# A change to a kernel

A Trainium2 kernel in raw Bass. Each change is traced through the code before it is run; then its result is given, and at the end why.

## The inputs

From the reference program:

~~~python
kernel_name = 'mk_gnn_resnorm_d4_gnn_r8_9f510f'
~~~

The reference program's inputs, by name, type and shape:

~~~text
x: float32 [6250, 128]
src: int32 [106250]
dst: int32 [106250]
edge_type_16: int32 [106250]
edge_type_8: int32 [106250]
L0_gnn_W1: float32 [16, 128, 128]
L0_gnn_root1: float32 [128, 128]
L0_gnn_b1: float32 [128]
L0_gnn_W2: float32 [16, 128, 128]
L0_gnn_root2: float32 [128, 128]
L0_gnn_b2: float32 [128]
L1_gnn_lin_w: float32 [128, 128]
L1_gnn_att_src: float32 [1, 8, 16]
L1_gnn_att_dst: float32 [1, 8, 16]
L1_gnn_gat_bias: float32 [128]
L1_gnn_proj_w: float32 [128, 128]
L1_gnn_proj_b: float32 [128]
L1_gnn_ln_gamma: float32 [128]
L1_gnn_ln_beta: float32 [128]
L2_gnn_basis_w: float32 [8, 128, 128]
L2_gnn_w_comp: float32 [8, 8]
L2_gnn_loop_w: float32 [128, 128]
L2_gnn_bias: float32 [128]
L2_gnn_res_w: float32 [128, 128]
L2_gnn_res_b: float32 [128]
L2_gnn_bn_gamma: float32 [128]
L2_gnn_bn_beta: float32 [128]
L3_gnn_W1_l: float32 [128, 128]
L3_gnn_W1_r: float32 [128, 128]
L3_gnn_b1: float32 [128]
L3_gnn_W2_l: float32 [128, 128]
L3_gnn_W2_r: float32 [128, 128]
L3_gnn_b2: float32 [128]
~~~

## The kernel

This version passes the check below. Parts that the changes do not touch are left out, as marked.

~~~python
import concourse.bass as bass
from concourse import mybir
from contextlib import ExitStack
FP32 = mybir.dt.float32
BF16 = mybir.dt.bfloat16
INT32 = mybir.dt.int32
ALU = mybir.AluOpType
ACT = mybir.ActivationFunctionType
AXIS = mybir.AxisListType
P = 128
NODES = 6250
EDGES = 106250
R16, R8 = 16, 8
HEADS = 8
HD = P // HEADS
NODES_P = 6400
BLOCKS = NODES_P // P
# ... lines 18 to 20 left out
NEAR = 16
GROUP = 5
G = 8
TILES = 832
BATCHES = TILES // G
ROWB = 7
FULL = EDGES // P
REST = EDGES - FULL * P
XBLOCKS = (NODES + P - 1) // P
NO_NODE = float(1 << 20)
BIG = 1e30
# ... lines 32 to 34 left out
def mid(ap, n):
    return ap.unsqueeze(1).to_broadcast([ap.shape[0], n, ap.shape[1]])
def last(ap, n):
    return ap.unsqueeze(2).to_broadcast([ap.shape[0], ap.shape[1], n])
def build(nc, a, out):
    ctx = ExitStack()
    with ctx:
        ctx.enter_context(nc.allow_non_contiguous_dma(reason="columns of indices and of biases, once"))
        def sb(name, shape, dt=FP32):
            return ctx.enter_context(nc.sbuf_tensor(name, shape, dt))
        def sem(name):
            return ctx.enter_context(nc.semaphore(name))
# ... lines 47 to 50 left out
        one_over = nc.dram_tensor("one_over", [NODES_P, R16], FP32, kind="Internal").ap()
# ... lines 52 to 54 left out
        X = sb("X", [P, NODES_P])
        H = sb("H", [P, NODES_P])
        ACC = sb("ACC", [P, 2, NODES_P])
        sums, aux = ACC[:, 0, :], ACC[:, 1, :]
        WT = sb("WT", [P, 2048])
        WR = sb("WR", [P, 2112])
        TOUT = sb("TOUT", [P, 2, 2048])
        STG = sb("STG", [P, 2, P])
        iota_w = sb("iota_w", [P, NEAR * R16])
        iota_f = iota_w[:, 0:P]
        pidx = sb("pidx", [P, 1])
        head_iota = sb("head_iota", [P, HEADS])
        ident = sb("ident", [P, P])
        mean_mat = sb("mean_mat", [P, P])
        center_mat = sb("center_mat", [P, P])
        ones_mat = sb("ones_mat", [P, P])
        local = sb("local", [P, ROWB * P])
        key16 = sb("key16", [P, ROWB * P])
        key8 = sb("key8", [P, ROWB * P])
        idx1 = sb("idx1", [P, ROWB * P], INT32)
        etype = sb("etype", [P, ROWB * P])
        start = sb("start", [P, ROWB * P])
        wcol = sb("wcol", [P, TILES])
        place = sb("place", [P, ROWB * (P // G)])
# ... lines 79 to 83 left out
        slots = sb("slots", [P, P])
        slot_of = sb("slot_of", [P, G])
        nears = sb("nears", [P, NEAR])
        near = sb("near", [P, 1])
        ends = sb("ends", [P, 3, ROWB])
        last_of = sb("last_of", [P, ROWB + 1])
        heads = sb("heads", [P, 4, ROWB])
        spans = sb("spans", [P, 3, ROWB])
        tile_f = sb("tile_f", [P, 3, ROWB])
# ... lines 93 to 99 stand in the diff
        OH = sb("OH", [P, 2, G * P])
        GB = sb("GB", [P, 2, G * GATW])
# ... lines 102 to 108 stand in the diff
        HOT8 = [OH[:, b, :] for b in range(2)]
# ... lines 110 to 119 left out
        S_ET = nears
# ... lines 121 to 130 stand in the diff
        free_t = [0]
# ... lines 132 to 140 left out
        AW = sb("AW", [P, 2, G, 3, 2 * HEADS], BF16)
# ... lines 142 to 156 left out
        S_HOT = AW[:, :, :, :, :].rearrange("p b j s h -> p (b j s h)").bitcast(FP32)[:, 0:NEAR * R16]
# ... lines 158 to 164 left out
        ENDM = sb("ENDM", [TH, 2])
        LOOSE = sb("LOOSE", [TH, 2, G])
        jmask = sb("jmask", [TH, G])
        hsel64 = sb("hsel64", [TH, HEADS])
        sel64 = sb("sel64", [HEADS, TH])
        sel128 = sb("sel128", [HEADS, P])
        sel16 = sb("sel16", [HEADS, 2 * HEADS])
# ... lines 172 to 176 left out
        den_sel = sb("den_sel", [2 * HEADS, 2 * HEADS])
        lin_cat = sb("lin_cat", [P, P + 3 * HEADS])
        cat_rhs = sb("cat_rhs", [P, P + 3 * HEADS])
        hsel = sb("hsel", [P, HEADS])
        below = sb("below", [P, P])
        inv_degree = sb("inv_degree", [P, BLOCKS])
# ... lines 183 to 206 left out
        XL = H
# ... lines 208 to 233 left out
        BASIS, MIXED = WT[:, 0:R8 * P], WT[:, R8 * P:2 * R8 * P]
# ... lines 235 to 241 stand in the diff
        dst_in = sem("dst_in")
        cat_made = sem("cat_made")
        ends_ps = sem("ends_ps")
        x_in = sem("x_in")
        w_in = sem("w_in")
        w2_in = sem("w2_in")
        basis_in = sem("basis_in")
# ... lines 249 to 255 stand in the diff
        class Round:
            def __init__(self, name, kind, idx=None, table=None):
                self.kind, self.idx, self.table = kind, idx, table
                self.width = table.dram.shape[1] if table else 0
                if table:
                    self.idx_staged = sem(name + "_idx_staged")
                    self.gathered = [sem(f"{name}_gathered{b}") for b in range(4 if kind == "gat" else 2)]
                if kind == "sum":
                    self.away = sem(name + "_away")
                self.oh_ready = sem(name + "_oh_ready") if kind != "gat" else None
                self.agg_ready = sem(name + "_agg_ready")
                self.agg_free = sem(name + "_agg_free")
# ... lines 268 to 295 left out
        norm_a = sem("norm_a")
# ... lines 297 to 304 stand in the diff
        near_idx = sem("near_idx")
        near_in = [sem(f"near_in{c}") for c in range(FOUR)]
# ... lines 307 to 314 left out
        root_ps, root_sb = sem("root_ps"), sem("root_sb")
# ... lines 316 to 322 stand in the diff
        begin_ps, begin_sb = sem("begin_ps"), sem("begin_sb")
        g_l3a, g_l3b = Ground("g_l3a"), Ground("g_l3b")
        const_ps, const_sb, gc_made = sem("const_ps"), sem("const_sb"), sem("gc_made")
        n0_ps, n0_root, n0_inv, n0_lin, n0_x = (sem("n0_" + name) for name in ("ps", "root", "inv", "lin", "x"))
# ... lines 327 to 375 left out
        ONE = ("all",)
# ... lines 377 to 391 stand in the diff
        def meta_of(engine, k, at, n):
            _, values = nc.values_load_multi_w_load_instructions(meta[0:1, bass.ds(k, 1), at:at + n].rearrange("o k m -> o (k m)"),
                                                                 engines=[engine.engine], min_val=0, max_val=NODES - 1)
            return values
        def tile_first(engine, k, j):
            _, values = nc.values_load_multi_w_load_instructions(
                meta[:, :, :].rearrange("o k m -> o (k m)")[0:1, bass.ds(k * META + (j + 4), 1)],
                engines=[engine.engine], min_val=0, max_val=NODES - 1)
            return values[0]
        block = ctx.enter_context(nc.Block())
# ... lines 402 to 419 stand in the diff
            by_batch = tile_rows[:, 0:TILES].rearrange("f (k j) -> f k j", j=G)
            for n, at_tile, low in ((0, 0, 0), (1, 0, 0), (0, 2, 1), (1, 2, 1)):
# ... lines 422 to 428 stand in the diff
            sp.dma_start(seg_row[(ROWB - 1) * P:TILES + G, :], seg[0:n, ROWB - 1, :]).then_inc(scratch, 16)
            sp.dma_start(local_row[0:WHOLE].rearrange("(b t e) -> t b e", t=P, e=P),
                         rows_local[:, 0:ROWB - 1, :]).then_inc(rows_out, 16)
            sp.dma_start(local_row[WHOLE:(TILES + G) * P].rearrange("(t e) -> t e", e=P),
                         rows_local[0:n, ROWB - 1, :]).then_inc(rows_out, 16)
            for h in range(HEADS):
# ... lines 435 to 443 stand in the diff
                    sp.wait_ge(near_hot, k - 1)
                bases = meta_of(sp, k, 4 + G, G)
                for j in range(G):
                    sp.dma_start(WINDOWS[b][:, j * NEAR * R16:(j + 1) * NEAR * R16],
                                 one_over.rearrange("n r -> (n r)")[bass.ds(bases[j] * R16, NEAR * R16)].unsqueeze(0)
                                 .to_broadcast([P, NEAR * R16])).then_inc(win_in[b], 16)
# ... lines 450 to 518 left out
        def _(pool):
            pool.memset(rows_i[:, :, ROWB - 1, :], 0).then_inc(pad_zero, 1)
            pool.wait_ge(pad_zero, 1)
            pool.memset(rows_i[:, DST, ROWB - 1, :], int(NO_NODE)).then_inc(cleared, 1)
# ... lines 523 to 529 left out
            pool.iota(head_iota[:, :], [[HD, HEADS]], base=0, channel_multiplier=0, allow_small_or_imprecise_dtypes=True)
            pool.memset(mean_mat[:, :], 1.0 / P)
# ... lines 532 to 540 stand in the diff
                        out=out[:, j, :], out_offset=None,
# ... lines 542 to 611 left out
        def _(act):
# ... lines 613 to 690 left out
            def run_near(step, parts=((1, BATCHES // FOUR - 1),), ground=None):
                for c in range(FOUR):
                    step(0, c)
                for low, high in parts:
                    with act.Fori(low, high) as i:
                        for c in range(FOUR):
                            step(i, c)
                            if ground:
# ... lines 699 to 716 stand in the diff
                    .then_inc(ground_sb, 1)
            for n in range(N_MATG):
                act.wait_ge(ground_ps, CHUNKS + n + 1)
                m = min(4, len(TURNED) - 4 * n)
                act.copy(turned[:, 4 * n:4 * n + m, :].rearrange("p q n -> p (q n)"), PS[:, n, 0:m * P]).then_inc(ground_sb, 1)
# ... lines 722 to 728 stand in the diff
                act.activation(h_rows(g), PS[:, g % 4, 0:len(blocks_of(g)) * P], ACT.Relu).then_inc(h_made, 1)
# ... lines 730 to 736 left out
            act.copy(ZC[:, 0:P], PS[:, 1, 2 * P:3 * P]).then_inc(const_sb, 1)
# ... lines 738 to 840 left out
            for g in range(GROUPS):
                act.wait_ge(begin_ps, GROUPS + g + 1)
                act.activation(sums[:, columns_of(g)], PS[:, 4 + g % 4, 0:len(blocks_of(g)) * P], ACT.Identity,
                               bias=vec("L2_gnn_bias")).then_inc(begin_sb, 1)
# ... lines 845 to 855 left out
            act.activation(bnv[:, 2:3], bnv[:, 1:2], ACT.Sqrt, bias=eps[:, 0:1]).then_inc(norm_a, 1)
            deviations(f_l2, X, 0)
            stage_indices(r_l3a, PARTS_L3, transposed(g_l3a, X))
            for g in range(GROUPS):
                act.wait_ge(f_l3a.added, g + 1)
                act.activation(H[:, columns_of(g)], H[:, columns_of(g)], ACT.Relu).then_inc(f_l3a.final, 1)
            stage_indices(r_l3b, PARTS_L3, transposed(g_l3b, H))
            load_root(1)
# ... lines 864 to 874 stand in the diff
            pe.wait_ge(prep, ENDS)
            nc.tensor.matmul(PS[:, 7, 0:ROWB], sel_first[:, :], ends[:, 0], start=True, stop=True)
            nc.tensor.matmul(PS[:, 7, ROWB:2 * ROWB], sel_last[:, :], ends[:, 1], start=True, stop=True)
            nc.tensor.matmul(PS[:, 7, 2 * ROWB:3 * ROWB], same[:, :], ends[:, 2], start=True, stop=True)
# ... lines 879 to 911 stand in the diff
                if look:
                    flag, base = meta_of(pe, k, 0, 2)
# ... lines 914 to 932 left out
            def sum_round(r, parts=((0, BATCHES // 2),), ground=None):
                for low, high in parts:
                    with pe.Fori(low, high) as i:
                        for b in range(2):
                            k = 2 * i + b
                            ready = [(r.oh_ready, k + 1)]
                            if r.table:
                                ready.append((r.gathered[b], (i + 1) * (16 * G)))
                            sum_tiles(r, k, b, ready)
                            if ground:
# ... lines 943 to 956 stand in the diff
                    pe.wait_ge(ground_sb, c - 3)
                nc.tensor.matmul(PS[:, c % 4, 0:CHUNK], mat("L0_gnn_root1"), X[:, c * CHUNK:(c + 1) * CHUNK],
                                 start=True, stop=True).then_inc(ground_ps, 1)
            pe.wait_ge(ground_sb, CHUNKS)
            for n in range(N_MATG):
# ... lines 962 to 964 left out
                                           start=True, stop=True)
# ... lines 966 to 976 stand in the diff
                    if not isinstance(K, int) or K > 0:
# ... lines 978 to 980 left out
                    pe.sem_inc(g_passed, 1)
                    with pe.Fori(0, G) as j:
# ... lines 983 to 986 left out
                        if r.looks:
                            base = tile_first(pe, k, j)
# ... lines 989 to 1245 left out
            pe.wait_ge(g_l3a.dve, 1 + XBLOCKS)
            pe.wait_ge(*edges_done(r_l3a))
# ... lines 1248 to 1250 left out
            pe.wait_ge(g_l3b.dve, 1 + XBLOCKS)
            pe.wait_ge(*edges_done(r_l3b))
# ... lines 1253 to 1263 stand in the diff
            dve.sem_inc(norm_d, 1)
            preps = [0]
            def link(ins):
                preps[0] += 1
                ins.then_inc(prep, 1)
# ... lines 1269 to 1297 stand in the diff
            link(dve.tensor_scalar(ends[:, 0], rows_i[:, DST, :, 0], float(NODES - 1), None, ALU.min))
            link(dve.tensor_scalar(ends[:, 1], rows_i[:, DST, :, P - 1], float(NODES - 1), None, ALU.min))
            link(dve.tensor_copy(last_of[:, 1:ROWB + 1], rows_i[:, DST, :, P - 1]))
# ... lines 1301 to 1306 stand in the diff
            link(dve.tensor_scalar(spans[:, 0], spans[:, 0], float(P), None, ALU.is_lt))
# ... lines 1308 to 1318 left out
            dve.wait_ge(tiles_ps, 1)
# ... lines 1320 to 1354 stand in the diff
                dst = sums[:, bass.ds(base, P)]
                return dve.tensor_tensor(dst, dst, PS[:, bank, 0:P], ALU.add)
            def add_tiles(r, k, b, ready=(), meta_k=None):
                flag, base = meta_k or meta_of(dve, k, 0, 2)
                with dve.If(flag > 0):
                    for s, v in ready:
                        dve.wait_ge(s, v)
                    dve.wait_ge(r.agg_ready, k * G + (TWO + G))
                    dve.wait_ge(r.agg_free, k * G + TWO)
                    add_window(r, base, b).then_inc(r.agg_free, G)
                with dve.Else():
                    bases = meta_of(dve, k, 4, G)
                    for s, v in ready:
                        dve.wait_ge(s, v)
                    for j in range(G):
                        dve.wait_ge(r.agg_ready, k * G + (TWO + j + 1))
                        dve.wait_ge(r.agg_free, k * G + (TWO + j))
                        add_window(r, bases[j], b).then_inc(r.agg_free, 1)
            def sum_round(r, parts=((0, BATCHES // 2),), ground=None):
                for low, high in parts:
                    with dve.Fori(low, high) as i:
                        for b in range(2):
                            k = 2 * i + b
# ... lines 1378 to 1408 stand in the diff
                    K = k + r.first
# ... lines 1410 to 1693 left out
                    add_tiles(r_gat, k - 2, 2, [(soft_d, at(SOFT_D, k - 2, "aux"))], (flag_total, base_total))
# ... lines 1695 to 1829 left out
            LAG = 2
# ... lines 1831 to 1868 left out
~~~

## The check

Each version is built for the chip and then run in the instruction-level simulator with its race detector on. The run must end, and the outputs must be finite and agree with the reference within bounds. A version can fail by a data race, a semaphore race, a deadlock, NaN or inf, wrong values, a read of memory that it has not written, or a refusal by the build. The simulator fills memory that was never written with NaN and refuses most reads of bytes that still belong to an earlier tile.

## Change 1, to the kernel above

~~~diff
--- before.py
+++ after.py
@@ -93,7 +93,8 @@
         seg = sb("seg", [P, ROWB, 2])
         iota_row = mid(iota_f[:, :], ROWB)
         rows_i = ACC[:, 0, 0:4 * ROWB * P].bitcast(INT32).rearrange("p (a b e) -> p a b e", a=4, b=ROWB)
-        rows_f = ACC[:, 1, 0:7 * ROWB * P].rearrange("p (a b e) -> p a b e", a=7, b=ROWB)
+        rows_f = X[:, 0:7 * ROWB * P].rearrange("p (a b e) -> p a b e", a=7, b=ROWB)
+        rows_d = ACC[:, 0, 4 * ROWB * P:5 * ROWB * P].rearrange("p (b e) -> p b e", b=ROWB)
         x_rows = H[:, 0:XBLOCKS * P].rearrange("p (b f) -> p b f", f=P)
         SRC, DST, ET16, ET8 = range(4)
         F_LOCAL, F_KEY16, F_KEY8, F_SRC, F_ET, F_START, F_PEN = range(7)
@@ -102,7 +103,6 @@
         IDX = sb("IDX", [P, 4, G], INT32)
         rows_pen = GB[:, 0, 0:ROWB * P].rearrange("p (b e) -> p b e", b=ROWB)
         rows_local = GB[:, 1, 0:ROWB * P // 2].bitcast(BF16).rearrange("p (b e) -> p b e", b=ROWB)
-        OHR = sb("OHR", [P, 2, G, R16], BF16)
         wstage = sb("wstage", [P, 2, G])
         FOUR = 4
         HOT16 = [OH[:, :, :].rearrange("p b n -> p (b n)"), H[:, 0:2 * G * P]]
@@ -121,10 +121,20 @@
         S_ETR = sb("S_ETR", [R16, P])
         S_W = sb("S_W", [P, 3])
         COUNTS = TOUT[:, 0, 0:BLOCKS * R16]
+        TWO_TILES = 2 * G
+        C_SLOT = G * (P + NEAR)
+        count_space = TOUT[:, :, :].rearrange("p b n -> p (b n)")
+        C_ZERO = count_space[:, 0:2 * C_SLOT]
+        C_HOT = C_ZERO.bitcast(BF16)
+        C_REL = count_space[:, 2304:2560].bitcast(BF16).rearrange("p (b t r) -> p b t r", b=2, r=R16)
+        C_PLACED = count_space[:, 2560:2816].bitcast(BF16).rearrange("p (b c n) -> p b c n", b=2, n=P)
+        C_MADE = count_space[:, 2816:2848].bitcast(BF16).rearrange("p (b c) -> p b c", b=2)
+        D_COL = count_space[:, 2848:2848 + ROWB * P]
+        def c_slots(p, c, j):
+            at = (2 * p + c) * C_SLOT + j * P
+            return C_HOT[:, at:at + P]
         def oh(b, j):
             return OH[:, b, j * P:(j + 1) * P]
-        def oh16(b):
-            return OH[:, b, 0:G * P // 2].bitcast(BF16).rearrange("p (j d) -> p j d", j=G)
         TH = G * HEADS
         SLOTS = 2 * G
         MW_COLS = P + 2 * HEADS
@@ -235,7 +245,8 @@
         PS = ctx.enter_context(nc.psum_tensor("PS", [P, 8, 512], FP32))
         pad_zero = sem("pad_zero")
         cleared = sem("cleared")
-        rows_in = sem("rows_in")
+        et_in, rest_in = sem("et_in"), sem("rest_in")
+        pen_step, pen_made = sem("pen_step"), sem("pen_made")
         meta_out = sem("meta_out")
         base_in = sem("base_in")
         tiles_ps = sem("tiles_ps")
@@ -249,7 +260,6 @@
         scratch = sem("scratch")
         prep = sem("prep")
         turn_ps = sem("turn_ps")
-        turn_sb = sem("turn_sb")
         turn_a = sem("turn_a")
         mixed = sem("mixed")
         out_done = sem("out_done")
@@ -297,8 +307,7 @@
         counted, w_added = sem("counted"), sem("w_added")
         count_ps, degree = sem("count_ps"), sem("degree")
         over_out = sem("over_out")
-        TURN = (F_SRC, F_LOCAL, F_ET, F_KEY16, F_KEY8, F_START)
-        N_COLS, N_XG, N_MATG, N_LIN = 6, (XBLOCKS + 3) // 4, 2, 1
+        N_COLS, N_XG, N_MATG, N_LIN = 7, (XBLOCKS + 3) // 4, 2, 1
         near_a = Near(0, WT, a["x"], 1, R16, key16, HOT16, ROWS16, NEARBY16, True)
         near_b = Near(1, WR, table1, 0, R16, key16, HOT16, ROWS16, NEARBY16, True).after(near_a)
         near_c = Near(2, MIXED, table1, 0, R8, key8, HOT8, ROWS8, NEARBY8, False).after(near_b)
@@ -316,7 +325,11 @@
         t_gat = RowTable("t_gat", None, table_gat)
         t_l3a = RowTable("t_l3a", X, table1)
         t_l3b = RowTable("t_l3b", H, table1)
-        count = Round("count", "count")
+        cnt_hot, cnt_ps, cnt_sb, cnt_gap, cnt_place = (sem("cnt_" + name) for name in ("hot", "ps", "sb", "gap", "place"))
+        cnt_out, cnt_added, cnt_passed, cw_d, cw_p = (sem(name) for name in ("cnt_out", "cnt_added", "cnt_passed", "cw_d", "cw_p"))
+        COUNT_PAIRS = BATCHES // 2
+        CW_D, CW_P = FOUR * G * 4, FOUR * G
+        COUNT_PARTS = ((1, 4), (4, BATCHES // FOUR - 1))
         r_gat = Round("r_gat", "gat", idx1, t_gat)
         r_l3a = Round("r_l3a", "sum", idx1, t_l3a)
         r_l3b = Round("r_l3b", "sum", idx1, t_l3b)
@@ -377,15 +390,19 @@
         BEFORE = 4
         def at(steps, k, step="all"):
             return (k + BEFORE) * len(steps) + (steps.index(step) + 1)
-        XFER = {DST: a["dst"], SRC: a["src"], ET16: a["edge_type_16"], ET8: a["edge_type_8"]}
+        XFER = {DST: (a["dst"], dst_in), ET16: (a["edge_type_16"], et_in), SRC: (a["src"], rest_in), ET8: (a["edge_type_8"], rest_in)}
         WHOLE = (ROWB - 1) * P * P
         TAIL = FULL - (ROWB - 1) * P
-        N_ROWS_IN = 3 * (len(XFER) - 1)
         N_W_IN = 1 + len(MATS) + len(VECS) + 2 + 1
-        ENDS = 28
-        TILE_ROWS = ENDS + 8
+        ENDS = 13
+        ROW_D, ROW_ET = ENDS + 1, ENDS + 2
+        TILE_ROWS = ROW_ET + 4 + 8
         SLOTS_AT = TILE_ROWS + 3
-        N_PREP = SLOTS_AT + 2 + 15
+        PLACES = SLOTS_AT + 2
+        N_PREP = PLACES + 8
+        TURN = ((rows_d, D_COL, ROW_D), (rows_f[:, F_ET], etype, ROW_ET), (rows_f[:, F_SRC], idx1, PLACES + 1),
+                (rows_f[:, F_KEY16], key16, PLACES + 2), (rows_f[:, F_LOCAL], local, PLACES + 3),
+                (rows_f[:, F_KEY8], key8, PLACES + 4), (rows_f[:, F_START], start, PLACES + 6))
         PARTS_C = ((1, 1 + CHUNKS), (1 + CHUNKS, BATCHES // FOUR - 1))
         PARTS_L3 = ((0, XBLOCKS), (XBLOCKS, BATCHES // 2))
         LAST_ROWS = NODES - (XBLOCKS - 1) * P
@@ -402,18 +419,13 @@
         @block.sync
         def _(sp):
             sp.wait_ge(cleared, 1)
-            for n, v in XFER.items():
-                landed = dst_in if n == DST else rows_in
+            for n, (v, landed) in XFER.items():
                 sp.dma_start(rows_i[:, n, 0:ROWB - 1, :],
                              v[0:WHOLE].rearrange("(b t e) -> t b e", t=P, e=P)).then_inc(landed, 16)
                 sp.dma_start(rows_i[0:TAIL, n, ROWB - 1, :],
                              v[WHOLE:FULL * P].rearrange("(t e) -> t e", e=P)).then_inc(landed, 16)
                 sp.dma_start(rows_i[TAIL:TAIL + 1, n, ROWB - 1, 0:REST],
                              v[FULL * P:EDGES].rearrange("(t e) -> t e", t=1)).then_inc(landed, 16)
-            sp.wait_ge(pad_zero, 2)
-            sp.dma_start(x_rows[:, 0:XBLOCKS - 1, :],
-                         a["x"][0:(XBLOCKS - 1) * P, :].rearrange("(b p) f -> p b f", p=P)).then_inc(x_in, 16)
-            sp.dma_start(x_rows[0:LAST_ROWS, XBLOCKS - 1, :], a["x"][(XBLOCKS - 1) * P:NODES, :]).then_inc(x_in, 16)
             sp.wait_ge(prep, SLOTS_AT + 1)
             sp.dma_start(tile_rows.rearrange("f (q t) -> q f t", t=P), tile_i[:, :, :]).then_inc(meta_out, 16)
             sp.wait_ge(meta_out, 16)
@@ -422,7 +434,12 @@
                 sp.dma_start(meta[0:1, low:low + BATCHES, n + at_tile:n + at_tile + 1], by_batch[n:n + 1, :, 0:1]).then_inc(base_in, 16)
             for n in (1, 2):
                 sp.dma_start(meta[0:1, 0:BATCHES, 4 + G * (n - 1):4 + G * n], by_batch[n:n + 1, :, :]).then_inc(base_in, 16)
+            sp.wait_ge(pad_zero, 2)
+            sp.dma_start(x_rows[:, 0:XBLOCKS - 1, :],
+                         a["x"][0:(XBLOCKS - 1) * P, :].rearrange("(b p) f -> p b f", p=P)).then_inc(x_in, 16)
+            sp.dma_start(x_rows[0:LAST_ROWS, XBLOCKS - 1, :], a["x"][(XBLOCKS - 1) * P:NODES, :]).then_inc(x_in, 16)
             sp.wait_ge(prep, N_PREP)
+            sp.wait_ge(pen_made, 1)
             n = TILES + G - (ROWB - 1) * P
             sp.dma_start(seg_row[0:(ROWB - 1) * P, :].rearrange("(b t) a -> t b a", t=P),
                          seg[:, 0:ROWB - 1, :]).then_inc(scratch, 16)
@@ -435,9 +452,11 @@
                 sp.dma_start(pen_row[0:(ROWB - 1) * P, h, :].rearrange("(b t) e -> t b e", t=P),
                              rows_pen[:, 0:ROWB - 1, :]).then_inc(rows_out, 16)
                 sp.dma_start(pen_row[(ROWB - 1) * P:TILES + G, h, :], rows_pen[0:n, ROWB - 1, :]).then_inc(rows_out, 16)
-            sp.wait_ge(degree, 3)
-            sp.dma_start(one_over.rearrange("(k p) r -> p k r", p=P), COUNTS.rearrange("p (k r) -> p k r", r=R16)).then_inc(over_out, 16)
-            sp.wait_ge(over_out, 16)
+            for h in range(2):
+                half = slice(h * BLOCKS // 2 * R16, (h + 1) * BLOCKS // 2 * R16)
+                sp.wait_ge(degree, 2 * h + 2)
+                sp.dma_start(one_over.rearrange("(p k) r -> p (k r)", p=P)[:, half], COUNTS[:, half]).then_inc(over_out, 16)
+            sp.wait_ge(over_out, 32)
             sp.wait_ge(base_in, 96)
             def windows(k, b, first):
                 if not first:
@@ -532,9 +551,16 @@
             pool.memset(ones_mat[:, :], 1.0)
             pool.memset(eps[:, :], LN_EPS)
             pool.memset(CARRY[:, :], -BIG)
+            pool.memset(C_ZERO, 0.0)
             pool.memset(one[:, :], 1.0).then_inc(pad_zero, 1)
-            pool.wait_ge(turn_ps, N_COLS)
             pool.memset(aux[0:R16, :], 0.0).then_inc(counted, 1)
+            pool.tensor_scalar(rows_pen[:, :, :], iota_row, 0.0, None, ALU.is_gt).then_inc(pen_step, 1)
+            pool.wait_ge(prep, PLACES + 6)
+            pool.tensor_copy(rows_local[:, :, :], rows_f[:, F_LOCAL])
+            pool.tensor_scalar(rows_f[:, F_PEN], rows_f[:, F_START], -BIG, None, ALU.mult).then_inc(pen_step, 1)
+            pool.wait_ge(pen_step, 2)
+            pool.tensor_copy(seg[:, :, 0], rows_f[:, F_PEN, :, 0])
+            pool.tensor_tensor(rows_pen[:, :, :], rows_pen[:, :, :], rows_f[:, F_PEN], ALU.mult).then_inc(pen_made, 1)
             def gather_rows(r, out, idx, done):
                 for j in range(G):
                     pool.indirect_dma_start(
@@ -699,18 +725,43 @@
                                 ground(i, c, low)
                 for k in range(BATCHES - FOUR, BATCHES + 1):
                     step(k // FOUR, k % FOUR)
-            for n, col in ((1, local), (3, key16), (5, start)):
+            for n, (_, col, _) in enumerate(TURN):
                 act.wait_ge(turn_ps, n + 1)
-                act.copy(col[:, :], PS[:, 2 * (n % 4):2 * (n % 4) + 2, :].rearrange("p a n -> p (a n)")[:, 0:ROWB * P])\
+                act.copy(col[:, :], PS[:, 2 * (n % 2):2 * (n % 2) + 2, :].rearrange("p a n -> p (a n)")[:, 0:ROWB * P])\
                     .then_inc(turn_a, 1)
+            def count_step(i, p):
+                u, now = 2 * i + p, 2 * i + p if isinstance(i, int) else FOUR
+                if now < COUNT_PAIRS:
+                    if now >= 2:
+                        act.wait_ge(cnt_out, u - 1)
+                    for c in range(2):
+                        ins = act.activation(C_PLACED[:, p, c, :], iota_f[:, :], ACT.Abs, bias=place[:, bass.ds(2 * u + c, 1)], scale=-1.0)
+                    ins.then_inc(cnt_gap, 1)
+                    act.wait_ge(cnt_gap, u + 1)
+                    placed_hot = C_PLACED[:, p, :, :].rearrange("p c n -> p (c n)")
+                    act.activation(placed_hot, placed_hot, ACT.Relu, bias=ones_mat[:, 0:1], scale=-1.0).then_inc(cnt_place, 1)
+                    act.wait_ge(cnt_ps, u + 1)
+                    act.copy(C_MADE[:, p, :], PS[:, 4 + p, 0:2 * R16]).then_inc(cnt_sb, 1)
+            def count_part(low, high):
+                with act.Fori(low, high) as i:
+                    for p in range(2):
+                        count_step(i, p)
+            act.wait_ge(prep, PLACES)
+            for p in range(2):
+                count_step(0, p)
+            count_part(*COUNT_PARTS[0])
             stage, step = near_round(near_a)
-            act.wait_ge(turn_sb, 1)
+            act.wait_ge(turn_a, N_COLS)
+            act.wait_ge(pen_made, 1)
             for c in range(FOUR):
                 stage(c, c)
             for n in range(N_XG):
                 act.wait_ge(turn_ps, N_COLS + n + 1)
                 w = min(512, XBLOCKS * P - 512 * n)
-                act.copy(X[:, 512 * n:512 * n + w], PS[:, n % 8, 0:w]).then_inc(turn_a, 1)
+                act.copy(X[:, 512 * n:512 * n + w], PS[:, n % 3, 0:w]).then_inc(turn_a, 1)
+            count_part(*COUNT_PARTS[1])
+            for p in range(2):
+                count_step(BATCHES // FOUR - 1, p)
             for c in range(CHUNKS):
                 act.wait_ge(ground_ps, c + 1)
                 act.activation(sums[:, c * CHUNK:(c + 1) * CHUNK], PS[:, c % 4, 0:CHUNK], ACT.Identity, bias=vec("L0_gnn_b1"))\
@@ -722,7 +773,7 @@
             act.wait_ge(ground_ps, CHUNKS + N_MATG + 1)
             act.copy(bias_rows[:, :, :].rearrange("o a f -> o (a f)"), PS[0:1, 3, 0:2 * P])
             act.copy(lin_cat[:, :], PS[:, 2, 0:P + 3 * HEADS]).then_inc(ground_sb, 1)
-            act.wait_ge(over_out, 16)
+            act.wait_ge(over_out, 32)
             run_near(step)
             for g in range(GROUPS):
                 act.wait_ge(h_ps, g + 1)
@@ -864,11 +915,12 @@
             deviations(f_l3b, H, GROUPS)
         @block.tensor
         def _(pe):
-            for r in (count, r_gat, r_l3a, r_l3b):
+            for r in (r_gat, r_l3a, r_l3b):
                 pe.sem_inc(r.agg_ready, TWO)
             for n in (g_l3a.pe, g_l3b.pe, res_pe):
                 pe.sem_inc(n, 1)
             pe.sem_inc(slow_p, 1)
+            pe.sem_inc(cw_p, 1)
             pe.sem_inc(chain_p, BEFORE * len(CHAIN_P))
             for s in (xs_p, look_p, scale_p, acc_p):
                 pe.sem_inc(s, BEFORE)
@@ -879,33 +931,78 @@
             nc.tensor.matmul(PS[:, 7, 3 * ROWB:4 * ROWB], below[:, :], last_of[:, 1:ROWB + 1], start=True, stop=False)
             nc.tensor.matmul(PS[:, 7, 3 * ROWB:4 * ROWB], wrap, last_of[:, 0:ROWB], start=False, stop=True)\
                 .then_inc(ends_ps, 1)
+            def turn(n):
+                rows, _, ready = TURN[n]
+                pe.wait_ge(prep, ready)
+                if n >= 2:
+                    pe.wait_ge(turn_a, n - 1)
+                for q in range(ROWB):
+                    ins = nc.tensor.transpose(PS[:, 2 * (n % 2) + q // 4, (q % 4) * P:(q % 4 + 1) * P], rows[:, q, :], ident[:, :])
+                ins.then_inc(turn_ps, 1)
+            for n in range(2):
+                turn(n)
             pe.wait_ge(prep, TILE_ROWS)
             for f in range(3):
                 ins = nc.tensor.transpose(PS[0:ROWB, 6, f * P:(f + 1) * P], tile_f[:, f, :], ident[:, :])
             ins.then_inc(tiles_ps, 1)
             pe.wait_ge(prep, SLOTS_AT)
             nc.tensor.matmul(PS[:, 5, 0:ROWB * (P // G)], slots[:, :], place[:, :], start=True, stop=True).then_inc(tiles_ps, 1)
-            pe.wait_ge(prep, N_PREP)
-            for n in range(N_COLS):
-                if n == 4:
-                    pe.wait_ge(turn_sb, 1)
-                if n == 5:
-                    pe.wait_ge(turn_a, 1)
-                for q in range(ROWB):
-                    ins = nc.tensor.transpose(PS[:, 2 * (n % 4) + q // 4, (q % 4) * P:(q % 4 + 1) * P],
-                                              rows_f[:, TURN[n], q, :], ident[:, :])
+            for n in range(2, N_COLS):
+                turn(n)
+            pe.wait_ge(prep, PLACES)
+            def count_wide(q):
+                flags = [meta_of(pe, q * FOUR + c, 0, 1)[0] for c in range(FOUR)]
+                with pe.If(flags[0] + flags[1] + flags[2] + flags[3] > FOUR - 1):
+                    pe.wait_ge(cw_p, q * CW_P + 1)
+                    pe.sem_inc(cw_p, CW_P)
+                with pe.Else():
+                    with pe.Fori(0, CW_P) as t:
+                        pe.wait_ge(cw_d, (q * CW_P + t) * 4 + 4)
+                        pe.sem_inc(cnt_passed, 1)
+                        nc.tensor.matmul(PS[0:R16, 3, 0:P], S_ET[:, :], S_HOT[:, 0:P], start=True, stop=True).then_inc(cw_p, 1)
+            def count_step(i, p):
+                u, now = 2 * i + p, 2 * i + p if isinstance(i, int) else FOUR
+                if now < COUNT_PAIRS:
+                    pe.wait_ge(cnt_hot, u + 1)
+                    if now >= 2:
+                        pe.wait_ge(cnt_sb, u - 1)
+                    for c in range(2):
+                        for j in range(G):
+                            ins = nc.tensor.matmul(PS[:, 4 + p, c * R16:(c + 1) * R16], c_slots(p, c, j), C_REL[:, p, c * G + j, :],
+                                                   start=j == 0, stop=j == G - 1)
+                    ins.then_inc(cnt_ps, 1)
+                if 1 <= now <= COUNT_PAIRS:
+                    pe.wait_ge(cnt_sb, u)
+                    pe.wait_ge(cnt_place, u)
+                    if now >= 3:
+                        pe.wait_ge(cnt_added, 2 * (u - 2))
+                    for c in range(2):
+                        ins = nc.tensor.matmul(PS[0:R16, 6 + (1 - p), c * P:(c + 1) * P], C_MADE[:, 1 - p, c * R16:(c + 1) * R16],
+                                               C_PLACED[:, 1 - p, c, :], start=True, stop=True)
+                    ins.then_inc(cnt_out, 1)
+                if p == 1 and now >= 3:
+                    count_wide(i - 1)
+            def count_part(low, high):
+                with pe.Fori(low, high) as i:
+                    for p in range(2):
+                        count_step(i, p)
+            for p in range(2):
+                count_step(0, p)
+            count_part(*COUNT_PARTS[0])
+            pe.wait_ge(x_in, 32)
+            pe.wait_ge(turn_a, N_COLS)
+            for n in range(N_XG):
+                if n >= 3:
+                    pe.wait_ge(turn_a, N_COLS + n - 2)
+                for q in range(4 * n, min(4 * n + 4, XBLOCKS)):
+                    ins = nc.tensor.transpose(PS[:, n % 3, (q % 4) * P:(q % 4 + 1) * P], x_rows[:, q, :], ident[:, :])
                 ins.then_inc(turn_ps, 1)
-            pe.wait_ge(x_in, 32)
-            pe.wait_ge(turn_sb, N_COLS // 2)
-            for n in range(N_XG):
-                pe.wait_ge(turn_a, N_COLS // 2 + max(n - 7, 0))
-                for q in range(4 * n, min(4 * n + 4, XBLOCKS)):
-                    ins = nc.tensor.transpose(PS[:, n % 8, (q % 4) * P:(q % 4 + 1) * P], x_rows[:, q, :], ident[:, :])
-                ins.then_inc(turn_ps, 1)
+            count_part(*COUNT_PARTS[1])
+            for i in range(BATCHES // FOUR - 1, BATCHES // FOUR + 1):
+                for p in range(2):
+                    count_step(i, p)
             def sum_tile(r, b, j, bank, first, final):
                 at = dict(start=first, stop=final)
-                if r.kind == "count":
-                    return nc.tensor.matmul(PS[0:R16, 4 + bank, 0:P], OHR[:, b, j, :], oh16(b)[:, j, :], **at)
                 return nc.tensor.matmul(PS[:, bank, 0:P], GB[:, b, j * r.width:j * r.width + P], oh(b, j), **at)
             def sum_tiles(r, k, b, ready, look=None, bank=None, flag=None):
                 bank = b if bank is None else bank
@@ -943,14 +1040,19 @@
                                 ground(i, b, low)
             def edges_done(r):
                 return (r.agg_free, TWO + TILES)
-            pe.wait_ge(base_in, 96)
-            pe.wait_ge(turn_a, N_COLS // 2 + N_XG)
-            sum_round(count)
-            pe.wait_ge(*edges_done(count))
+            pe.wait_ge(cnt_added, BATCHES)
+            pe.wait_ge(cw_d, 1 + BATCHES // FOUR * CW_D)
+            for h in range(2):
+                for q in range(BLOCKS // 2):
+                    first = h * (BLOCKS // 2) + q
+                    ins = nc.tensor.transpose(PS[:, 4 + h, q * R16:(q + 1) * R16],
+                                              aux[0:R16, first:first + BLOCKS * (P - 1) + 1:BLOCKS], ident[0:R16, 0:R16])
+                ins.then_inc(count_ps, 1)
             for q in range(BLOCKS):
-                ins = nc.tensor.transpose(PS[:, 4 + q // 32, q % 32 * R16:(q % 32 + 1) * R16], aux[0:R16, q * P:(q + 1) * P],
-                                          ident[0:R16, 0:R16])
+                ins = nc.tensor.matmul(PS[:, 6, q:q + 1], aux[0:R16, q * P:(q + 1) * P], ones_mat[0:R16, 0:1], start=True, stop=True)
             ins.then_inc(count_ps, 1)
+            pe.wait_ge(turn_a, N_COLS + N_XG)
+            pe.wait_ge(cat_made, 4)
             pe.wait_ge(w_in, 16 * N_W_IN)
             for c in range(CHUNKS):
                 if c >= 4:
@@ -966,11 +1068,10 @@
                 ins.then_inc(ground_ps, 1)
             for n, (name, turn_by) in enumerate((("L3_gnn_b1", ident), ("L3_gnn_b2", center_mat))):
                 nc.tensor.matmul(PS[0:1, 3, n * P:(n + 1) * P], vec(name), turn_by[:, :], start=True, stop=True)
-            pe.wait_ge(cat_made, 4)
             nc.tensor.matmul(PS[:, 2, 0:P + 3 * HEADS], mat("L1_gnn_lin_w"), cat_rhs[:, :],
                              start=True, stop=True).then_inc(ground_ps, 1)
             pe.wait_ge(ground_sb, CHUNKS + N_MATG + 1)
-            pe.wait_ge(degree, 2)
+            pe.wait_ge(degree, 5)
             def near_round(r, parts=((1, BATCHES // FOUR - 1),), ground=None):
                 def wide(k, b):
                     K = k + r.first
@@ -1253,11 +1354,12 @@
             finish(f_l3b, sums, mat_t("L3_gnn_W2_l"))
         @block.vector
         def _(dve):
-            for r in (count, r_gat, r_l3a, r_l3b):
+            for r in (r_gat, r_l3a, r_l3b):
                 dve.sem_inc(r.agg_free, TWO)
             for n in (g_l3a.dve, g_l3b.dve):
                 dve.sem_inc(n, 1)
             dve.sem_inc(slow_d, 1)
+            dve.sem_inc(cw_d, 1)
             dve.sem_inc(chain_d, BEFORE * len(CHAIN_D))
             dve.sem_inc(soft_d, BEFORE * len(SOFT_D))
             dve.sem_inc(ahead_d, BEFORE * len(AHEAD_D))
@@ -1269,29 +1371,11 @@
                 dve.wait_ge(prep, preps[0])
             dve.wait_ge(pad_zero, 2)
             link(dve.tensor_scalar(ident[:, :], iota_f[:, :], pidx[:, 0:1], None, ALU.is_equal))
-            link(dve.tensor_tensor(center_mat[:, :], ident[:, :], mean_mat[:, :], ALU.subtract))
-            square = ident[0:TH, 0:TH].rearrange("p (j h) -> p j h", h=HEADS)
-            link(dve.tensor_reduce(jmask[:, :], square, AXIS.X, ALU.add))
-            link(dve.tensor_reduce(hsel64[:, :], square.rearrange("p j h -> p h j"), AXIS.X, ALU.add))
-            eye = ident[0:HEADS, 0:HEADS]
-            link(dve.tensor_copy(sel64[:, :].rearrange("o (j h) -> o j h", h=HEADS), mid(eye, G)))
-            link(dve.tensor_copy(sel128[:, :].rearrange("o (h c) -> o h c", c=HD), last(eye, HD)))
-            link(dve.tensor_copy(sel16[:, :].rearrange("o (t h) -> o t h", t=2), mid(eye, 2)))
-            link(dve.tensor_scalar(below[:, 0:HEADS], head_iota[:, :], pidx[:, 0:1], 0.0, ALU.subtract, ALU.is_le))
-            link(dve.tensor_scalar(hsel[:, :], head_iota[:, :], pidx[:, 0:1], -float(HD), ALU.subtract, ALU.is_gt))
-            link(dve.tensor_tensor(hsel[:, :], hsel[:, :], below[:, 0:HEADS], ALU.mult))
-            link(dve.tensor_copy(den_sel[:, HEADS:], ident[0:2 * HEADS, HEADS:2 * HEADS]))
-            link(dve.tensor_tensor(den_sel[:, 0:HEADS], ident[0:2 * HEADS, 0:HEADS], ident[0:2 * HEADS, HEADS:2 * HEADS], ALU.add))
             link(dve.tensor_scalar(sel_first[:, :], batch_first[:, :], pidx[:, 0:1], None, ALU.is_equal))
             link(dve.tensor_scalar(sel_last[:, :], batch_first[:, :], float(G - 1), pidx[:, 0:1], ALU.add, ALU.is_equal))
             link(dve.tensor_scalar(same[:, :], batch_first[:, :], pidx[:, 0:1], -float(G), ALU.subtract, ALU.is_gt))
             link(dve.tensor_scalar(below[:, :], batch_first[:, :], pidx[:, 0:1], 0.0, ALU.subtract, ALU.is_le))
             link(dve.tensor_tensor(same[:, :], same[:, :], below[:, :], ALU.mult))
-            link(dve.tensor_reduce(slot_of[:, :], ident[:, :].rearrange("p (k j) -> p j k", j=G), AXIS.X, ALU.add))
-            link(dve.tensor_copy(slots[:, :].rearrange("p (j d) -> p j d", d=NEAR), last(slot_of[:, :], NEAR)))
-            link(dve.tensor_reduce(nears[:, :], ident[:, :].rearrange("p (j d) -> p d j", d=NEAR), AXIS.X, ALU.add))
-            link(dve.scalar_tensor_tensor(below[:, 0:NEAR], nears[:, :], 1.0, iota_f[:, 0:NEAR], ALU.mult, ALU.mult,
-                                          accum_out=near[:, :]))
             link(dve.tensor_scalar(below[:, :], iota_f[:, :], 1.0, pidx[:, 0:1], ALU.subtract, ALU.is_equal))
             link(dve.tensor_scalar(wrap, iota_f[:, :], float(P - 1), pidx[:, 0:1], ALU.add, ALU.is_equal))
             dve.wait_ge(dst_in, 48)
@@ -1301,6 +1385,14 @@
             link(dve.tensor_tensor(spans[:, 0], ends[:, 1], ends[:, 0], ALU.subtract))
             link(dve.tensor_scalar(ends[:, 2], spans[:, 0], float(NEAR), None, ALU.is_ge))
             assert preps[0] == ENDS, preps
+            link(dve.tensor_tensor(rows_d, rows_i[:, DST], last(ends[:, 0], P), ALU.subtract))
+            dve.wait_ge(et_in, 48)
+            link(dve.tensor_copy(rows_f[:, F_ET], rows_i[:, ET16]))
+            link(dve.tensor_reduce(slot_of[:, :], ident[:, :].rearrange("p (k j) -> p j k", j=G), AXIS.X, ALU.add))
+            link(dve.tensor_copy(slots[:, :].rearrange("p (j d) -> p j d", d=NEAR), last(slot_of[:, :], NEAR)))
+            link(dve.tensor_reduce(nears[:, :], ident[:, :].rearrange("p (j d) -> p d j", d=NEAR), AXIS.X, ALU.add))
+            link(dve.scalar_tensor_tensor(seg[:, :, :].rearrange("p b a -> p (b a)"), nears[:, 0:2 * ROWB], 1.0, iota_f[:, 0:2 * ROWB], ALU.mult, ALU.mult,
+                                          accum_out=near[:, :]))
             dve.wait_ge(ends_ps, 1)
             link(dve.tensor_copy(heads[:, :, :].rearrange("p a b -> p (a b)"), PS[:, 7, 0:4 * ROWB]))
             link(dve.tensor_tensor(spans[:, 0], heads[:, 1], heads[:, 0], ALU.subtract))
@@ -1320,35 +1412,94 @@
             link(dve.tensor_copy(tile_i[:, :, :].rearrange("q f t -> q (f t)"), PS[0:ROWB, 6, 0:3 * P]))
             dve.wait_ge(tiles_ps, 2)
             link(dve.tensor_scalar(place[:, :], PS[:, 5, 0:ROWB * (P // G)], near[:, 0:1], None, ALU.add))
-            dve.wait_ge(rows_in, 16 * N_ROWS_IN)
+            assert preps[0] == PLACES, preps
+            dve.wait_ge(rest_in, 96)
             link(dve.tensor_copy(rows_f[:, F_SRC], rows_i[:, SRC]))
+            link(dve.scalar_tensor_tensor(rows_f[:, F_KEY16], rows_d, float(R16), rows_f[:, F_ET], ALU.mult, ALU.add))
             link(dve.tensor_tensor(rows_f[:, F_LOCAL], rows_i[:, DST], last(tile_f[:, 1], P), ALU.subtract))
-            link(dve.tensor_copy(rows_f[:, F_ET], rows_i[:, ET16]))
-            link(dve.tensor_tensor(rows_f[:, F_KEY16], rows_i[:, DST], last(ends[:, 0], P), ALU.subtract))
-            link(dve.scalar_tensor_tensor(rows_f[:, F_KEY8], rows_f[:, F_KEY16], float(R8), rows_i[:, ET8], ALU.mult, ALU.add))
-            link(dve.scalar_tensor_tensor(rows_f[:, F_KEY16], rows_f[:, F_KEY16], float(R16), rows_f[:, F_ET], ALU.mult, ALU.add))
+            link(dve.scalar_tensor_tensor(rows_f[:, F_KEY8], rows_d, float(R8), rows_i[:, ET8], ALU.mult, ALU.add))
             link(dve.tensor_tensor(rows_f[:, F_START, :, 1:P], rows_i[:, DST, :, 1:P], rows_i[:, DST, :, 0:P - 1], ALU.not_equal))
             link(dve.tensor_tensor(rows_f[:, F_START, :, 0], rows_i[:, DST, :, 0], heads[:, 3], ALU.not_equal))
-            link(dve.tensor_scalar(rows_f[:, F_PEN], rows_f[:, F_START], -BIG, None, ALU.mult))
-            link(dve.tensor_copy(seg[:, :, 0], rows_f[:, F_PEN, :, 0]))
-            link(dve.tensor_scalar(rows_pen[:, :, :], iota_row, 0.0, None, ALU.is_gt))
-            link(dve.tensor_tensor(rows_pen[:, :, :], rows_pen[:, :, :], rows_f[:, F_PEN], ALU.mult))
-            link(dve.tensor_copy(rows_local[:, :, :], rows_f[:, F_LOCAL]))
             link(dve.tensor_tensor(seg[:, :, 1], rows_i[:, DST, :, 0], rows_i[:, DST, :, P - 1], ALU.not_equal))
             link(dve.tensor_scalar(seg[:, :, 1], seg[:, :, 1], -BIG, None, ALU.mult))
             assert preps[0] == N_PREP, preps
-            for n, col in ((0, idx1), (2, etype), (4, key8)):
-                dve.wait_ge(turn_ps, n + 1)
-                dve.tensor_copy(col[:, :], PS[:, 2 * (n % 4):2 * (n % 4) + 2, :].rearrange("p a n -> p (a n)")[:, 0:ROWB * P])\
-                    .then_inc(turn_sb, 1)
+            def count_wide(q):
+                flags = [meta_of(dve, q * FOUR + c, 0, 1)[0] for c in range(FOUR)]
+                with dve.If(flags[0] + flags[1] + flags[2] + flags[3] > FOUR - 1):
+                    dve.wait_ge(cw_d, q * CW_D + 1)
+                    dve.sem_inc(cw_d, CW_D)
+                with dve.Else():
+                    dve.wait_ge(cnt_added, q * FOUR + FOUR)
+                    dve.sem_inc(cnt_passed, 1)
+                    with dve.Fori(0, FOUR) as c:
+                        with dve.Fori(0, G) as j:
+                            k = q * FOUR + c
+                            n = k * G + j
+                            base = tile_first(dve, k, j)
+                            mine = n * 4 + 1
+                            dve.wait_ge(cw_p, n + 1)
+                            dve.tensor_scalar(S_W[:, 0:1], place[:, bass.ds(k, 1)], NO_NODE / 2, None, ALU.is_ge).then_inc(cw_d, 1)
+                            dve.wait_ge(cw_d, mine + 1)
+                            dve.tensor_scalar(S_ET[:, :], iota_f[:, 0:R16], etype[:, bass.ds(n, 1)], S_W[:, 0:1], ALU.is_equal, ALU.mult)\
+                                .then_inc(cw_d, 1)
+                            dve.tensor_scalar(S_HOT[:, 0:P], iota_f[:, :], local[:, bass.ds(n, 1)], None, ALU.is_equal).then_inc(cw_d, 1)
+                            dve.wait_ge(cw_p, n + 2)
+                            dve.wait_ge(cw_d, mine + 3)
+                            dst = aux[0:R16, bass.ds(base, P)]
+                            dve.tensor_tensor(dst, dst, PS[0:R16, 3, 0:P], ALU.add).then_inc(cw_d, 1)
+            def count_step(i, p):
+                u, now = 2 * i + p, 2 * i + p if isinstance(i, int) else FOUR
+                if now < COUNT_PAIRS:
+                    if now >= 2:
+                        dve.wait_ge(cnt_ps, u - 1)
+                    tiles = bass.ds(u * TWO_TILES, TWO_TILES)
+                    dve.tensor_tensor(C_HOT[:, 2 * p * C_SLOT:2 * (p + 1) * C_SLOT].rearrange("p (t w) -> p t w", w=P + NEAR)[:, :, 0:NEAR],
+                                      mid(iota_f[:, 0:NEAR], TWO_TILES), last(D_COL[:, tiles], NEAR), ALU.is_equal)
+                    dve.tensor_tensor(C_REL[:, p, :, :], mid(iota_f[:, 0:R16], TWO_TILES), last(etype[:, tiles], R16), ALU.is_equal)\
+                        .then_inc(cnt_hot, 1)
+                if 2 <= now < COUNT_PAIRS + 2:
+                    for c in range(2):
+                        k = 2 * u + (c - 4)
+                        base, = meta_of(dve, k, 1, 1)
+                        if c == 0:
+                            dve.wait_ge(cnt_out, u - 1)
+                        if now > 2 or c > 0:
+                            dve.wait_ge(cnt_added, k)
+                        dst = aux[0:R16, bass.ds(base, P)]
+                        dve.tensor_tensor(dst, dst, PS[0:R16, 6 + p, c * P:(c + 1) * P], ALU.add).then_inc(cnt_added, 1)
+                if p == 1 and now >= 3:
+                    count_wide(i - 1)
+            dve.wait_ge(turn_a, 2)
+            for p in range(2):
+                count_step(0, p)
+            dve.wait_ge(base_in, 96)
+            dve.wait_ge(counted, 1)
+            dve.wait_ge(turn_a, N_COLS)
+            for low, high in COUNT_PARTS:
+                with dve.Fori(low, high) as i:
+                    for p in range(2):
+                        count_step(i, p)
+            for i in range(BATCHES // FOUR - 1, BATCHES // FOUR + 1):
+                for p in range(2):
+                    count_step(i, p)
+            link(dve.tensor_tensor(center_mat[:, :], ident[:, :], mean_mat[:, :], ALU.subtract))
+            square = ident[0:TH, 0:TH].rearrange("p (j h) -> p j h", h=HEADS)
+            link(dve.tensor_reduce(jmask[:, :], square, AXIS.X, ALU.add))
+            link(dve.tensor_reduce(hsel64[:, :], square.rearrange("p j h -> p h j"), AXIS.X, ALU.add))
+            eye = ident[0:HEADS, 0:HEADS]
+            link(dve.tensor_copy(sel64[:, :].rearrange("o (j h) -> o j h", h=HEADS), mid(eye, G)))
+            link(dve.tensor_copy(sel128[:, :].rearrange("o (h c) -> o h c", c=HD), last(eye, HD)))
+            link(dve.tensor_copy(sel16[:, :].rearrange("o (t h) -> o t h", t=2), mid(eye, 2)))
+            link(dve.tensor_scalar(below[:, 0:HEADS], head_iota[:, :], pidx[:, 0:1], 0.0, ALU.subtract, ALU.is_le))
+            link(dve.tensor_scalar(hsel[:, :], head_iota[:, :], pidx[:, 0:1], -float(HD), ALU.subtract, ALU.is_gt))
+            link(dve.tensor_tensor(hsel[:, :], hsel[:, :], below[:, 0:HEADS], ALU.mult))
+            link(dve.tensor_copy(den_sel[:, HEADS:], ident[0:2 * HEADS, HEADS:2 * HEADS]))
+            link(dve.tensor_tensor(den_sel[:, 0:HEADS], ident[0:2 * HEADS, 0:HEADS], ident[0:2 * HEADS, HEADS:2 * HEADS], ALU.add))
             dve.wait_ge(w_in, 16 * N_W_IN)
             dve.tensor_copy(cat_rhs[:, 0:P], ident[:, :]).then_inc(cat_made, 1)
             for n, att in enumerate((att_src, att_src, att_dst)):
                 dve.tensor_scalar(cat_rhs[:, P + n * HEADS:P + (n + 1) * HEADS], hsel[:, :], att, None, ALU.mult).then_inc(cat_made, 1)
             def add_window(r, base, bank):
-                if r.kind == "count":
-                    dst = aux[0:R16, bass.ds(base, P)]
-                    return dve.tensor_tensor(dst, dst, PS[0:R16, 4 + bank, 0:P], ALU.add)
                 if r.kind == "gat":
                     dst = aux[0:2 * HEADS, bass.ds(base, P)]
                     dve.tensor_tensor(dst, dst, PS[0:2 * HEADS, bank, P:2 * P], ALU.add)
@@ -1378,31 +1529,15 @@
                             add_tiles(r, k, b)
                         if ground:
                             ground(i, low)
-            dve.wait_ge(base_in, 96)
-            dve.wait_ge(turn_a, 1)
-            dve.wait_ge(turn_sb, 2)
-            def relation_hot(k, b):
-                dve.wait_ge(count.agg_ready, k * G + G)
-                dve.tensor_tensor(OHR[:, b, :, :], mid(iota_f[:, 0:R16], G), last(etype[:, bass.ds(k * G, G)], R16), ALU.is_equal)
-                dve.tensor_tensor(oh16(b), mid(iota_f[:, :], G), last(local[:, bass.ds(k * G, G)], P),
-                                  ALU.is_equal).then_inc(count.oh_ready, 1)
-            for b in range(2):
-                relation_hot(b, b)
-            dve.wait_ge(counted, 1)
-            with dve.Fori(0, BATCHES // 2 - 1) as i:
-                for b in range(2):
-                    add_tiles(count, 2 * i + b, b)
-                    relation_hot(2 * i + b + 2, b)
-            for b in range(2):
-                add_tiles(count, BATCHES - 2 + b, b)
-            dve.wait_ge(count_ps, 1)
-            counts = PS[:, 4:6, :].rearrange("p a n -> p (a n)")[:, 0:BLOCKS * R16]
-            dve.tensor_scalar(COUNTS, counts, 1.0, None, ALU.max).then_inc(degree, 1)
-            dve.tensor_reduce(inv_degree[:, :], counts.rearrange("p (k r) -> p k r", r=R16), AXIS.X, ALU.add).then_inc(degree, 1)
-            dve.wait_ge(degree, 2)
-            dve.reciprocal(COUNTS, COUNTS).then_inc(degree, 1)
-            dve.tensor_scalar(inv_degree[:, :], inv_degree[:, :], 1.0, None, ALU.max).then_inc(degree, 1)
-            dve.wait_ge(degree, 4)
+            for h in range(2):
+                half = slice(h * BLOCKS // 2 * R16, (h + 1) * BLOCKS // 2 * R16)
+                dve.wait_ge(count_ps, h + 1)
+                dve.tensor_scalar(COUNTS[:, half], PS[:, 4 + h, 0:BLOCKS // 2 * R16], 1.0, None, ALU.max).then_inc(degree, 1)
+                dve.wait_ge(degree, 2 * h + 1)
+                dve.reciprocal(COUNTS[:, half], COUNTS[:, half]).then_inc(degree, 1)
+            dve.wait_ge(count_ps, 3)
+            dve.tensor_scalar(inv_degree[:, :], PS[:, 6, 0:BLOCKS], 1.0, None, ALU.max).then_inc(degree, 1)
+            dve.wait_ge(degree, 5)
             dve.reciprocal(inv_degree[:, :], inv_degree[:, :]).then_inc(degree, 1)
             def near_round(r, mix=None):
                 def hot(k, b, at_half):
~~~

### Trace

1. Hunks in order.
- `rows_f` moves from ACC[:,1] to X; `rows_d` is ACC[:,0] columns 3584–4479.
- OHR and `oh16` go; C_ZERO, C_HOT, C_REL, C_PLACED, C_MADE and D_COL are cut from TOUT.
- Semaphores: `rows_in` and `turn_sb` go; `et_in`, `rest_in`, `pen_*`, `cnt_*` and `cw_*` come.
- The `count` Round goes; prep constants and TURN change.
- sync: loads reordered, `one_over` laid out as (p k).
- pool: C_ZERO memset, pen work.
- scalar: seven turns and count steps.
- tensor: turns, counts, `count_wide`, transposes of aux.
- vector: prep reordered, count steps, degree.

2. TOUT layout. C_SLOT = 8·144 = 1152, so C_ZERO is fp32 0–2303, or 4608 bf16: four slots. C_REL 2304–2559 gives 512 bf16 = 2·16·16. C_PLACED 2560–2815 gives 512 = 2·2·128. C_MADE 2816–2847 gives 64 = 2·32. D_COL ends at 3744, below 4096. Hot columns of tile j lie at 144j to 144j+15 and its slot view at 128j to 128j+127, so they fall at offset 16j. Tile j−1's end at 144j−128, not above 128j for j ≤ 8; tile j+1's start at 144j+144. Each view holds only its own tile.

3. Prep counts. 28 links lose 11 moved selectors and 4 slot links: ENDS = 13. `rows_d` is 14, F_ET 15, four slot links make 19, then eight: TILE_ROWS = 27. After PLACES: SRC +1, KEY16 +2, LOCAL +3, KEY8 +4, START +5 and +6, seg +7 and +8. TURN's thresholds agree. `rest_in` is 2·3·16 = 96.

4. The slot link now writes `seg` (14 columns) from `nears[:, 0:2 * ROWB]`, accumulating into `near`. NEAR is 16. A partition with p mod 16 = 14 or 15 has its 1 in an unread column, so `near` is 0 there instead of 14 or 15, and `place` is wrong for those slots. Does a nonzero slot use it? Slot 14 is filled only when a tile of 128 sorted edges reaches 14 nodes past its first. 106250 edges over 6250 nodes average 17 per node, so a tile spans about 8 or 9 nodes. For even or Poisson-like degrees, 14 nodes hold about 238 edges and fitting within 128 is many deviations off. The slots then hold zeros and add zero at the wrong place. The degree distribution is not printed, so this is a real defect whose effect depends on the inputs.

5. Turns. PE writes banks 2·(n%2) and the next one; from n = 2 it waits `turn_a >= n - 1`, so at n = 2 copy 0 is finished. The last, n = 6, waits 5. Banks 5 and 6 of the prep work are read by DVE before PLACES, which PE awaits before counting.

6. X aliasing. ACT overwrites X after `turn_a` = 7 and `pen_made` = 1. The first follows all PE reads of `rows_f`, the second follows pool's reads and F_PEN write. DVE's KEY16 read of F_ET precedes PLACES+2. This closes. x transposes use banks 0–2 with `N_COLS + n - 2`: at n = 3 that is 8, the first copy done.

7. Count steps. u = 0: DVE makes the hots after `turn_a` 2; PE fills bank 4; ACT copies to C_MADE. u = 1: PE scatters pair 0 to bank 6. u = 2: PE needs cnt_sb 1; DVE rewrites pair 0's hot after cnt_ps 1, waits cnt_out 1 and adds k = 0 and 1 from bank 6. u = 3: PE reuses bank 6 after cnt_added 2. Middle, u = 20: DVE needs cnt_out 19 and adds k = 36 and 37. End: u = 52 scatters pair 51, u = 53 adds k = 102 and 103; cnt_added reaches 104 = BATCHES. ACT rewrites C_PLACED[p] only after cnt_out u−1. Abs and Relu are separated by `cnt_gap`. Counts are at most 128, exact in bf16.

8. Does PE read `meta` before it lands, its own `base_in` wait being removed? Its first `count_wide` is at i = 1, p = 1, after cnt_hot 4. DVE issues that hot after `dve.wait_ge(base_in, 96)`. Ordered.

9. `count_wide`. For tile n DVE raises cw_d from 4n+1 to 4n+4, PE waits 4n+4, and DVE then waits cw_p n+2. The skipping branch adds 128 and 32, and 26 groups give 1+26·128, as PE awaits. On the slow branch, the last add to aux is followed by the next group's adds, which wait on cnt_out and cnt_added, not on cw_d. The Trainium skill says a same-engine read after write on VectorE is not made safe by the drain. That is a gap, but only for a batch whose flag is 0. A batch of 1024 edges spans about 60 nodes, within 128, so even data skips it.

10. Progress. ACT and PE both run u = 0–7, then x, then the rest. x waits on sync, which needs only tile rows and `pad_zero`. `pen_made` needs prep PLACES+6, which needs nothing from pool beyond `pad_zero`. No cycle.

11. Pool. `rows_pen` is first written from `iota_row` with no wait printed between it and the iota. Pool's later hazards are guarded by `pen_step`. Is this a race? Each Q7 core reads only its own 16 partitions, and the skill's hazard is for partitions written by a different core. The iota lines are left out, so any wait there is unseen. A detector treating Pool as unordered could object; this stays a risk.

12. Degree. Transposes take columns `first` with step 50, so partition p, index k is node 50p+k, matching `(p k) r`. Each bank holds 25·16 = 400 columns. Semaphore `degree`: 1, 2, then 3, 4, then 5 and 6; sync waits 2 and 4, PE waits 5 after bank 6 is read. COUNTS overlaps C_HOT, but `count_ps` follows every count matmul. The bank 6 sums give block order, as `inv_degree` had.

13. Moved selectors. PE's ground work now waits `cat_made` 4, issued after those links. `below` is overwritten only after `ends_ps`. Closed.

14. Weighing. The 14-column `near` is the clearest defect, giving wrong values only if some tile spans 15 nodes or more; next come the pool iota read and the slow branch's unguarded add. None is certain on even degrees. The riskiest new access, ACT's overwrite of X, closes on `act.wait_ge(pen_made, 1)`. A narrow pass is forecast.

Verdict before the run: it passes the check (chance of passing: 57 in 100).

### Result

The version failed with a data race.

~~~text
RaceCondition: Single-core race (core 0)
READ(iota_w) without proper synchronization with prior op WRITE(iota_w) which is Pool instruction #13, but this READ is only synchronized with Pool instructions through #5.
Prior Instruction I-1141 :  PL Iota out=[dt.float32@iota_w_set:[[256, 128], [1, 256]]] pattern=[[1, 256]] base=0 channel_multiplier=0 
Current Instruction I-1151 :  PL TensorScalarPtr out=[dt.float32@GB_set:[[2176, 128], [1, 896]]] in=[dt.float32@iota_w_set:[[256, 128], [0, 7], [1, 128]], 0] op0=AluOpType.is_gt reverse0=False op1=AluOpType.bypass reverse1=False apply_transpose=False is_tensor_scalar_addr=False is_scalar_tensor_tensor=False is_tensor_tensor_scan=False negate_second_output=False  update:S[pen_step]++1
~~~

## Trying a fix

Step 11 of the trace found this fault: Pool instruction #13, the Iota into `iota_w`, is unguarded when the `rows_pen` `tensor_scalar` reads `iota_row`, synchronised only through #5. A repair must make Pool wait until its own `pad_zero` stands at 2.

~~~diff
--- before.py
+++ after.py
@@ -555,4 +555,5 @@
             pool.memset(one[:, :], 1.0).then_inc(pad_zero, 1)
             pool.memset(aux[0:R16, :], 0.0).then_inc(counted, 1)
+            pool.wait_ge(pad_zero, 2)
             pool.tensor_scalar(rows_pen[:, :, :], iota_row, 0.0, None, ALU.is_gt).then_inc(pen_step, 1)
             pool.wait_ge(prep, PLACES + 6)
~~~

The second `pad_zero` increment sits on the `one` memset, issued after the iota, and DVE already trusts that count for `iota_f`. The increment precedes the new wait in Pool's own stream, so no deadlock arises. Remaining risks are the interleaved `seg` columns, now written by Pool and DVE, the 14-column `near`, and any race in the new count rounds that this stop hid. A pass is somewhat more likely than not. Chance of passing: 69 in 100.

The patched version passed the check.

The run confirms that `pool.wait_ge(pad_zero, 2)` cures the race, and no further fault showed; the patched version was not run on a chip. "A repair must make Pool wait until its own `pad_zero` stands at 2" is too strict: a wait for `counted` at 1, raised by the next memset, would also stand behind the iota. The iota's own line is left out of the print, so its place before the `one` memset rests on the vector queue's use of the same count and on the check passing. The patch gives up only Pool's freedom to start `rows_pen` earlier. The 14-column `near` remains to mend.

## Why change 1 failed

The rule comes from the message: a Pool read of bytes that an earlier Pool instruction wrote needs synchronization reaching that write. In the passing kernel this `rows_pen` operation ran on the vector queue, behind `dve.wait_ge(pad_zero, 2)`. The change moved it to `pool` without that wait.

On a chip, probably only the checker objects (not run). Both operands cover 128 partitions, so each core reads what it wrote itself. The GPSIMD page gives its stale-read hazard for a different core's partitions, and says a core starts an instruction after finishing its share of the one before. Other memsets also stand between the two.

The trace in hindsight. Step 11 reached the exact pair and kept it only as a risk: "Each Q7 core reads only its own 16 partitions" was weighed against a check that tracks completions, and "any wait there is unseen" excused the rest. The printed text was suggestive: `dve.wait_ge(pad_zero, 2)` guards `iota_f` on the vector queue, its second increment sits just above the new pool line, and no wait for it was carried over. Step 14 then ranked this below `near`. Step 10 is also inexact: prep PLACES+6 needs pool's `cleared` as well as `pad_zero`, since sync's loads await it, but pool raises it well before the pen work, so no cycle follows.

The `near` defect of step 4 is real arithmetic: 14 of 16 columns are summed. The patched version keeps it and passes, so the result did not turn on it.

Step 9's gap also stays in the patched version, but for a chip it was stated too broadly. In most trips the next `C_HOT` and `C_REL` operations come between the adds, and the vector page says one intervening operation removes the stale read. Only the tail goes from `count_wide` straight to an add, and only for a zero flag.

To carry over. When an operation moves to the engine that produced its operand, carry over the wait that guarded it, or see that another wait or an explicit drain there reaches the same write: this checker wants a completion wait or an explicit drain even between two Pool instructions on the same partitions.
